# A change to a kernel

A Trainium2 kernel in Tile for eight cores. Each change is traced through the code before it is run; then its result is given, and at the end why.

## The inputs

From the reference program:

~~~python
kernel_name = 'mk_perceiver_d1_seqx_r4_191c13'
~~~

The reference program's inputs, by name, type and shape, before any split over the cores:

~~~text
x: bfloat16 [128, 32, 1024]
ctx_1024: bfloat16 [128, 257, 256]
mask_SxS2_ff0: bfloat16 [32, 257]
L0_attn_Lambda_ri: bfloat16 [64, 2]
L0_attn_p_ri: bfloat16 [64, 2]
L0_attn_q_ri: bfloat16 [64, 2]
L0_attn_Vc_ri: bfloat16 [64, 64, 2]
L0_attn_Ct_ri: bfloat16 [1, 64, 2]
L0_attn_Bp: bfloat16 [64, 1]
L0_attn_D: bfloat16 [1]
L0_attn_log_step: bfloat16 [1]
L0_ffn_A_w: bfloat16 [512, 1024]
L0_ffn_B_w: bfloat16 [1024, 512]
L0_ffn_Wq_w: bfloat16 [16, 1024]
L0_ffn_keys: bfloat16 [64, 16]
~~~

## The kernel

This version passes the check below.

~~~python
import numpy as np
import ml_dtypes
import concourse.bass as bass
import concourse.tile as tile
from concourse import mybir
from concourse.kernels.custom_comms.operand import DstId, get_peer_info, remote_transfer
from concourse.libnrt import PhysicalAddress
A = mybir.AluOpType
F = mybir.ActivationFunctionType
AX = mybir.AxisListType
f32 = mybir.dt.float32
bf16 = mybir.dt.bfloat16
PSUM = bass.MemoryType.PSUM
NB = 16
NT = 4
EPS = 1e-5
def input_shard_spec():
    c = ("core_a", "core_b", "hbm")
    return {"x": (c, None, None), "ctx_1024": (c, None, None)}
def _consts():
    p = np.arange(128)
    ident = np.eye(128)
    onehot = (np.arange(256)[None, :] % 32 == p[:, None] % 32).astype(float)
    col = np.arange(32)
    indk = np.zeros((128, 4, 2, 32))
    for bi in range(4):
        for h in range(2):
            indk[:, bi, h, :] = col[None, :] == (bi * 8 + h * 4 + p[:, None] // 32)
    cb = np.concatenate([ident, onehot, indk.reshape(128, 256), np.kron(np.eye(4), np.eye(32)[::-1])], axis=1)
    k = np.arange(1024)
    phi = np.pi * k / 1024
    cos2 = np.cos(phi).reshape(2, 512)
    sin2 = np.sin(phi).reshape(2, 512)
    cosn = np.repeat(cos2, 64, axis=0)
    sinn = np.repeat(sin2, 64, axis=0)
    kk = 128 * np.arange(8)[None, :] + p[:, None]
    cosc = np.cos(np.pi * kk / 1024)
    ph = 2 * np.pi * kk[:, None, :] * (np.arange(8)[None, :, None] + 0.5) / 1024
    er, ei = np.cos(ph), np.sin(ph)
    e = np.zeros((128, 2, 8, 2, 8))
    e[:, 0, :, 0, :] = er
    e[:, 0, :, 1, :] = -ei
    e[:, 1, :, 0, :] = ei
    e[:, 1, :, 1, :] = er
    ang = 2 * np.pi * np.outer(p, p) / 128
    dc = np.cos(ang) / 1024
    ds = -np.sin(ang) / 1024
    eye2 = np.zeros((128, 128))
    eye2[:64, :64] = np.eye(64)
    eye2[:64, 64:] = np.eye(64)
    tri = (p[:, None] < p[None, :]).astype(float)
    cf = np.concatenate([cosn, sinn, cosc, e.reshape(128, 256), dc, ds, eye2, tri], axis=1)
    return cb.astype(ml_dtypes.bfloat16), cf.astype(np.float32)
def kernel(tc, ins, outs):
    nc = tc.nc
    V, S, T, G = nc.vector, nc.scalar, nc.tensor, nc.gpsimd
    x, ctx, mask = ins["x"], ins["ctx_1024"], ins["mask_SxS2_ff0"]
    out = outs[0]
    cb_np, cf_np = _consts()
    cb_d = nc.inline_tensor(cb_np, name="const_b")
    cf_d = nc.inline_tensor(cf_np, name="const_f")
    from contextlib import ExitStack
    with ExitStack() as es:
        sb1 = es.enter_context(tc.tile_pool(name="sb1", bufs=1))
        sb2 = es.enter_context(tc.tile_pool(name="sb2", bufs=2))
        sb3 = es.enter_context(tc.tile_pool(name="sb3", bufs=3))
        psc = es.enter_context(tc.tile_pool(name="psc", bufs=2, space=PSUM))
        pmm = es.enter_context(tc.tile_pool(name="pmm", bufs=1, space=PSUM))
        pff = es.enter_context(tc.tile_pool(name="pff", bufs=1, space=PSUM))
        p1 = es.enter_context(tc.tile_pool(name="p1", bufs=1, space=PSUM))
        dr = es.enter_context(tc.tile_pool(name="dr", bufs=1, space=bass.MemoryType.DRAM))
        every = sb1.tile([128, 7, NT, 1024], bf16, name="every")
        xf = x[:, :, :].flatten_outer_dims()
        xt = [sb1.tile([128, 1024], bf16, name=f"x{t}") for t in range(NT)]
        cn = []
        def load_ctx(t, parts, extra=None):
            c = sb1.tile([128, 4, 2, 256], bf16, name=f"ctx{t}", tag="cx", bufs=3)
            cn.append(c)
            n = 4 // parts
            for i in range(parts):
                nc.sync.dma_start(
                    out=c[:, i * n:(i + 1) * n].rearrange("p b c f -> p b (c f)"),
                    in_=ctx[t * 4 + i * n:t * 4 + (i + 1) * n, 0:256, :].rearrange("b (p c) f -> p b (c f)", c=2))
                if extra is not None and i == 0:
                    nc.sync.dma_start(out=extra[:], in_=mask[:, :].unsqueeze(0).broadcast_to([4, 32, 257]))
        prm_b = sb1.tile([64, 6], bf16, name="prm_b")
        lam_b = sb1.tile([64, 2], bf16, name="lam_b")
        vc_b = sb1.tile([64, 64, 2], bf16, name="vc_b")
        bp_b = sb1.tile([64, 64], bf16, name="bp_b")
        ls_b = sb1.tile([64, 1], bf16, name="ls_b")
        d_b = sb1.tile([1, 1], bf16, name="d_b")
        cb = sb1.tile([128, 768], bf16, name="cb")
        cf = sb1.tile([128, 1800], f32, name="cf")
        warm = sb1.tile([1, 1], f32, name="warm")
        V.memset(warm[:], 0.0)
        S.activation(warm[:], warm[:], F.Exp)
        nhalf = sb1.tile([128, 1], f32, name="nhalf")
        V.memset(nhalf[:], -0.5)
        mrep = sb1.tile([128, 257], bf16, name="mrep")
        nc.sync.dma_start(out=xt[0][:], in_=xf[0:128, :])
        nc.sync.dma_start(out=cb[:], in_=cb_d[:, :])
        load_ctx(0, 4, mrep)
        nc.scalar.dma_start(out=vc_b[:], in_=ins["L0_attn_Vc_ri"][:, :, :])
        nc.scalar.dma_start(out=bp_b[:], in_=ins["L0_attn_Bp"][:, :].rearrange("n o -> o n").broadcast_to([64, 64]))
        nc.scalar.dma_start(out=prm_b[:, 0:2], in_=ins["L0_attn_Ct_ri"][0, :, :])
        nc.scalar.dma_start(out=prm_b[:, 2:4], in_=ins["L0_attn_q_ri"][:, :])
        nc.scalar.dma_start(out=prm_b[:, 4:6], in_=ins["L0_attn_p_ri"][:, :])
        nc.scalar.dma_start(out=lam_b[:], in_=ins["L0_attn_Lambda_ri"][:, :])
        nc.scalar.dma_start(out=ls_b[:], in_=ins["L0_attn_log_step"][:].unsqueeze(0).broadcast_to([64, 1]))
        ident = cb[:, 0:128]
        onehot = cb[:, 128:384]
        flip = cb[:, 640:768]
        indk = cb[:, 384:640].rearrange("p (b h c) -> p b h c", b=4, h=2)
        ctl = sb1.tile([NB, 256], bf16, name="ctl")
        nc.sync.dma_start(out=ctl[:], in_=ctx[:, 256, :])
        nc.sync.dma_start(out=cf[:], in_=cf_d[:, :])
        nc.sync.dma_start(out=d_b[:], in_=ins["L0_attn_D"][:].unsqueeze(0))
        v256 = sb1.tile([32, NT, 33], bf16, name="v256")
        V.memset(v256[:], 1.0)
        for t in range(NT):
            nc.sync.dma_start(
                out=v256[:, t, 0:32],
                in_=ctx[t * 4:t * 4 + 4, 256, :].rearrange("b (g d) -> b g d", d=32))
        a_n = sb1.tile([128, 4, 1024], bf16, name="a_n")
        b_n = sb1.tile([128, 8, 512], bf16, name="b_n")
        wq = sb1.tile([16, 1024], bf16, name="wq")
        ky = sb1.tile([64, 16], bf16, name="ky")
        nc.sync.dma_start(out=xt[1][:], in_=xf[128:256, :])
        load_ctx(1, 1)
        nc.sync.dma_start(out=a_n[:], in_=ins["L0_ffn_A_w"][:, :].rearrange("(j p) m -> p j m", p=128))
        nc.sync.dma_start(out=wq[:], in_=ins["L0_ffn_Wq_w"][:, :])
        nc.sync.dma_start(out=ky[:], in_=ins["L0_ffn_keys"][:, :])
        nc.sync.dma_start(out=b_n[:], in_=ins["L0_ffn_B_w"][:, :].rearrange("(j p) m -> p j m", p=128))
        for t in range(2, NT):
            nc.sync.dma_start(out=xt[t][:], in_=xf[t * 128:(t + 1) * 128, :])
            load_ctx(t, 1)
        v33 = [sb1.tile([128, 4, 2, 8, 33], bf16, name=f"v33_{t}") for t in range(2)]
        for t in range(2):
            V.memset(v33[t][:, :, :, :, 32:33], 1.0)
        ones = sb1.tile([128, 1], bf16, name="ones")
        V.memset(ones[:], 1.0)
        mz = sb1.tile([128, 32], bf16, name="mz")
        V.memset(mz[:], 0.0)
        mrows = [sb1.tile([128, 128], bf16, name=f"mrow{i}") for i in range(2)]
        for m in mrows:
            V.memset(m[:], 0.0)
        crow = sb1.tile([128, 1024], bf16, name="crow")
        V.memset(crow[:], 0.0)
        k256 = sb1.tile([128, 2, NB], bf16, name="k256")
        def tail_keys():
            V.tensor_copy(mz[0:32, :], mrep[0:32, 256:257].broadcast_to([32, 32]))
            ptl = p1.tile([128, 2, NB], bf16, name="ptl", tag="tr")
            for h in range(2):
                T.transpose(ptl[:, h], ctl[:, h * 128:(h + 1) * 128], ident[0:NB, 0:NB])
            V.tensor_copy(k256[:], ptl[:])
        kd = sb1.tile([128, NT, 4, 2, 32], bf16, name="kd")
        vd = sb1.tile([32, 2, 4, 8, 33], bf16, name="vd")
        def tails_k(t):
            for h in range(2):
                (V if t == 0 else G).tensor_tensor(
                    kd[:, t, :, h, :], indk[:, :, h, :],
                    k256[:, h, t * 4:t * 4 + 4].unsqueeze(2).broadcast_to([128, 4, 32]), A.mult)
        def tails_v(t):
            (V if t == 0 else G).tensor_tensor(
                vd[:, t % 2].rearrange("p b g e -> p (b g) e"),
                ident[0:32, 0:32].unsqueeze(2).broadcast_to([32, 32, 33]),
                v256[:, t, :].unsqueeze(1).broadcast_to([32, 32, 33]), A.mult)
        def rstd_of(mv, name, scale=1.0):
            ve = sb3.tile([128, 2], f32, name=name, tag="rstd")
            if scale == 1.0:
                V.tensor_scalar(ve[:, 0:1], mv[:, 1:2], EPS, None, A.add)
            else:
                V.tensor_scalar(ve[:, 0:1], mv[:, 1:2], EPS, scale, A.add, A.mult)
            G.tensor_tensor(ve[:, 1:2], ve[:, 0:1], nhalf[:], A.pow)
            return ve[:, 1:2]
        def stats(src, name):
            st = sb3.tile([128, 2, 6], f32, name=name + "s", tag="bst")
            for i in range(2):
                V.bn_stats(st[:, i], src[:, i * 512:(i + 1) * 512])
            mv = sb3.tile([128, 2], f32, name=name + "m", tag="bmv")
            V.bn_aggr(mv[:], st[:])
            return mv
        rcs = sb1.tile([128, 16, 8], f32, name="rcs")
        xp, qT, et, kT, ex, an, x1T = {}, {}, {}, {}, {}, {}, {}
        qs = {}
        def q_stats(t):
            mv = stats(xt[t], f"q{t}")
            rs = rstd_of(mv, f"qr{t}", 32.0)
            xp[t] = sb2.tile([128, 2, 4, 4, 32], bf16, name="xp", bufs=3)
            for h in range(2):
                (V if t == 0 else G).tensor_copy(xp[t][:, h], xt[t][:, h * 512:(h + 1) * 512].rearrange("p (g r d) -> p r g d", g=4, r=4))
            qs[t] = (mv, rs)
        def q_norm(t):
            mv, rs = qs[t]
            qn = sb2.tile([128, 1024], bf16, name="qn", bufs=1)
            V.tensor_scalar(qn[:], xp[t][:].rearrange("p h r g d -> p (h r g d)"), mv[:, 0:1], rs, A.subtract, A.mult)
            qs[t] = qn
        def q_trans(t):
            pq = p1.tile([128, 2, 4, 128], bf16, name="pq", tag="tr")
            qv = qs[t][:].rearrange("p (h r k) -> p h r k", h=2, r=4)
            for h in range(2):
                for r in range(4):
                    T.transpose(pq[:, h, r], qv[:, h, r], ident)
            qT[t] = sb2.tile([128, 2, 4, 128], bf16, name="qT")
            S.copy(qT[t][:], pq[:])
        def q_tail(t, safe=False):
            pe = p1.tile([32, 128], f32, name="pe", tag="tr")
            T.matmul(pe[:], lhsT=mz[:], rhs=onehot[:, 0:128], start=True, stop=False)
            for bi in range(4):
                for h in range(2):
                    T.matmul(pe[:].rearrange("p (r s) -> p r s", r=4), lhsT=kd[:, t, bi, h, :],
                             rhs=qT[t][:, h, :, bi * 32:bi * 32 + 32], start=False, stop=(bi == 3 and h == 1 and not safe))
            if safe:
                for bi in range(4):
                    T.matmul(pe[:], lhsT=place[:, 24 - 8 * bi:56 - 8 * bi], rhs=nmT[4 * t + bi][0:8, :], start=False,
                             stop=(bi == 3))
            et[t] = sb2.tile([32, 128], bf16, name="et")
            S.activation(et[t][:], pe[:], F.Exp)
        def keys(i):
            t, bi = divmod(i, 4)
            pk = p1.tile([128, 2, 256], bf16, name="pk", tag="tr")
            for h in range(2):
                for c in range(2):
                    T.transpose(pk[:, h, c * 128:(c + 1) * 128], cn[t][:, bi, c, h * 128:(h + 1) * 128], ident)
            kT[i] = sb2.tile([128, 2, 256], bf16, name="kT", bufs=3)
            (S.copy if 2 <= i < 5 else V.tensor_copy)(kT[i][:], pk[:])
        def vals(i):
            t, bi = divmod(i, 4)
            G.tensor_copy(v33[t % 2][:, bi, :, :, 0:32], cn[t][:, bi].rearrange("p c (g d) -> p c g d", d=32))
        pss = {}
        def scores(i, safe=False):
            t, bi = divmod(i, 4)
            ps = [psc.tile([128, 2, 2, 2, 128], f32, name="ps") for _ in range(2)]
            for c in range(2):
                for g in range(4):
                    lo = 32 * g
                    T.matmul(ps[g // 2][:, g % 2, :, c, :], lhsT=mrep[lo:lo + 32, c:256:2],
                             rhs=onehot[lo:lo + 32, :].rearrange("p (h k) -> p h k", h=2),
                             start=(c == 0), stop=False, skip_group_check=True)
            for c in range(2):
                for h in range(2):
                    for g in range(4):
                        lo = 32 * g
                        T.matmul(ps[g // 2][:, g % 2, h, c, :].rearrange("p (r s) -> p r s", r=4),
                                 lhsT=kT[i][lo:lo + 32, h, c * 128:(c + 1) * 128],
                                 rhs=qT[t][lo:lo + 32, h, :, bi * 32:bi * 32 + 32],
                                 start=False, stop=(c == 1 and h == 1 and not safe), skip_group_check=True)
            if safe:
                for c in range(2):
                    for h in range(2):
                        for g in range(4):
                            T.matmul(ps[g // 2][:, g % 2, h, c, :], lhsT=select[:, 4 * h + g, :], rhs=nmT[i][:],
                                     start=False, stop=(c == 1 and h == 1), skip_group_check=True)
            pss[i] = ps
        def expo(i, gp):
            e = sb3.tile([128, 2, 2, 2, 128], bf16, name="e", bufs=4)
            S.activation(e[:], pss[i][gp][:], F.Exp)
            ex[i, gp] = e
        nmT = {}
        place = select = None
        def max_setup():
            nonlocal place, select
            place = sb1.tile([8, 56], bf16, name="place")
            V.memset(place[:], 0.0)
            V.tensor_copy(place[:, 24:32], ident[0:8, 0:8])
            select = sb1.tile([128, 8, 128], bf16, name="select", tag="s4a")
            V.tensor_copy(select[:], ident[:, 0:8].unsqueeze(2).broadcast_to([128, 8, 128]))
        def maxes(i):
            t, bi = divmod(i, 4)
            qb = sb1.tile([128, 2, 4, 32], bf16, name="qb", tag="s4b")
            V.tensor_copy(qb[:], qT[t][:, :, :, bi * 32:bi * 32 + 32])
            m8 = sb1.tile([128, 8], f32, name="m8", tag="s4c")
            for h in range(2):
                for g in range(4):
                    lo = 32 * g
                    pm = p1.tile([128, 257], f32, name="pmax", tag="pv")
                    for c in range(2):
                        T.matmul(pm[:, c * 128:(c + 1) * 128], lhsT=onehot[lo:lo + 32, 0:128],
                                 rhs=mrep[lo:lo + 32, c:256:2], start=(c == 0), stop=False, skip_group_check=True)
                    T.matmul(pm[:, 256:257], lhsT=onehot[lo:lo + 32, 0:128], rhs=mrep[lo:lo + 32, 256:257],
                             start=False, stop=False, skip_group_check=True)
                    lq = qb[lo:lo + 32, h].rearrange("p r s -> p (r s)")
                    T.matmul(pm[:, 0:256], lhsT=lq, rhs=kT[i][lo:lo + 32, h, :], start=False, stop=False,
                             skip_group_check=True)
                    T.matmul(pm[:, 256:257], lhsT=lq, rhs=k256[lo:lo + 32, h, i:i + 1], start=False, stop=True,
                             skip_group_check=True)
                    V.tensor_reduce(m8[:, 4 * h + g:4 * h + g + 1], pm[:], AX.X, A.max)
            mb = sb1.tile([128, 8], bf16, name="m8b", tag="s4d")
            V.tensor_scalar(mb[:], m8[:], -1.0, None, A.mult)
            pt = p1.tile([8, 128], bf16, name="pmt", tag="tr")
            T.transpose(pt[:], mb[:], ident)
            nmT[i] = sb1.tile([128, 128], bf16, name=f"nmT{bi}", tag=f"nmT{bi}")
            V.memset(nmT[i][:], 0.0)
            V.tensor_copy(nmT[i][0:8, :], pt[:])
        pvs = {}
        def values(i, gp):
            t, bi = divmod(i, 4)
            if gp == 0:
                pv = pvs[i] = p1.tile([128, 8, 33], f32, name="pv", tag="pv")
                T.matmul(pv[:], lhsT=et[t][:], rhs=vd[:, t % 2, bi], start=True, stop=False, skip_group_check=True)
            pv = pvs[i]
            for g2 in range(2):
                for h in range(2):
                    g = h * 4 + gp * 2 + g2
                    for c in range(2):
                        T.matmul(pv[:, g, :], lhsT=ex[i, gp][:, g2, h, c, :], rhs=v33[t % 2][:, bi, c, g, :],
                                 start=False, stop=(gp == 1 and g2 == 1 and h == 1 and c == 1),
                                 skip_group_check=True)
            if gp == 0:
                return
            rc = rcs[:, i]
            V.reciprocal(rc, pv[:, :, 32])
            an[i] = sb1.tile([128, 8, 32], bf16, name=f"an{bi}", tag=f"an{bi}", bufs=2)
            V.tensor_tensor(an[i][:], pv[:, :, 0:32], rc.unsqueeze(2).broadcast_to([128, 8, 32]), A.mult)
        toep = sb1.tile([128, 1024], bf16, name="toep")
        def s4_gen():
            cosn, sinn = cf[:, 0:512], cf[:, 512:1024]
            cosc = cf[:, 1024:1032]
            ec = cf[:, 1032:1288].rearrange("p (o i) -> p o i", o=16)
            dc, ds = cf[:, 1288:1416], cf[:, 1416:1544]
            eye2 = cf[0:64, 1544:1672]
            tri = cf[:, 1672:1800]
            w = sb1.tile([64, 128], f32, name="s4w")
            G.tensor_tensor(w[:].rearrange("p (c j) -> p c j", c=2),
                            vc_b[:].rearrange("p j c -> p c j"),
                            bp_b[:].unsqueeze(1).broadcast_to([64, 2, 64]), A.mult)
            X = sb1.tile([64, 2, 2], f32, name="s4X")
            Y = sb1.tile([64, 2, 2], f32, name="s4Y")
            V.tensor_reduce(Y[:, 0, :], w[:].rearrange("p (c j) -> p c j", c=2), AX.X, A.add)
            G.tensor_copy(X[:], prm_b[:, 0:4].rearrange("p (a c) -> p a c", a=2))
            G.tensor_copy(Y[:, 1, :], prm_b[:, 4:6])
            prm = sb1.tile([64, 20], f32, name="prm")
            t1 = sb1.tile([64, 2, 2, 2], f32, name="s4t1")
            t2 = sb1.tile([64, 2, 2, 2], f32, name="s4t2")
            for i, tt in ((0, t1), (1, t2)):
                G.tensor_tensor(tt[:].rearrange("p a b c -> p a (b c)"),
                                X[:, :, i:i + 1].broadcast_to([64, 2, 4]),
                                Y[:].rearrange("p b c -> p (b c)").unsqueeze(1).broadcast_to([64, 2, 4]), A.mult)
            vm = prm[:, 0:16].rearrange("p (m a b c) -> p m a b c", m=2, a=2, b=2)
            G.tensor_tensor(vm[:, 0, :, :, 0], t1[:, :, :, 0], t2[:, :, :, 1], A.add)
            G.tensor_tensor(vm[:, 0, :, :, 1], t1[:, :, :, 1], t2[:, :, :, 0], A.subtract)
            G.tensor_copy(vm[:, 1, :, :, 0], vm[:, 0, :, :, 1])
            G.tensor_scalar(vm[:, 1, :, :, 1], vm[:, 0, :, :, 0], -1.0, None, A.mult)
            G.tensor_scalar(prm[:, 16:17], lam_b[:, 0:1], -1.0, None, A.mult)
            G.tensor_copy(prm[:, 17:18], lam_b[:, 1:2])
            ex = sb1.tile([64, 1], f32, name="s4ex")
            S.activation(ex[:], ls_b[:], F.Exp, scale=-1.0)
            G.tensor_scalar(prm[:, 18:19], ex[:], 2.0, None, A.mult)
            yield
            pp = pmm.tile([128, 19], f32, name="pp", tag="mm")
            T.matmul(pp[:], lhsT=eye2, rhs=prm[:, 0:19], start=True, stop=True)
            pm = sb1.tile([128, 19], f32, name="pm")
            V.tensor_copy(pm[:], pp[:])
            a = sb1.tile([128, 512], f32, name="s4a")
            b = sb1.tile([128, 512], f32, name="s4b")
            c = sb1.tile([128, 512], f32, name="s4c")
            d = sb1.tile([128, 512], f32, name="s4d")
            V.tensor_scalar(a[:], cosn, pm[:, 16:17], None, A.mult)
            V.tensor_scalar(c[:], cosn, pm[:, 17:18], None, A.mult)
            V.scalar_tensor_tensor(b[:], sinn, pm[:, 18:19], c[:], A.mult, A.subtract)
            yield
            V.tensor_tensor(c[:], a[:], a[:], A.mult)
            V.tensor_tensor(d[:], b[:], b[:], A.mult)
            V.tensor_tensor(d[:], d[:], c[:], A.add)
            for hf in (slice(0, 256), slice(256, 512)):
                yield
                V.reciprocal(c[:, hf], d[:, hf])
                V.tensor_tensor(a[:, hf], a[:, hf], c[:, hf], A.mult)
                V.tensor_tensor(b[:, hf], b[:, hf], c[:, hf], A.mult)
            yield
            ts = sb1.tile([128, 8, 8], f32, name="s4ts")
            for h in range(2):
                pt = (pmm if h else pff).tile([128, 4, 8], f32, name="pt", tag="mm" if h else "ff")
                lo = 64 * h
                for cc in range(4):
                    T.matmul(pt[:, cc, :], lhsT=a[lo:lo + 64, cc * 128:(cc + 1) * 128], rhs=pm[lo:lo + 64, 0:8],
                             start=(cc == 0), stop=False, skip_group_check=True)
                    T.matmul(pt[:, cc, :], lhsT=b[lo:lo + 64, cc * 128:(cc + 1) * 128], rhs=pm[lo:lo + 64, 8:16],
                             start=False, stop=(cc == 3), skip_group_check=True)
                V.tensor_copy(ts[:, h * 4:h * 4 + 4, :], pt[:])
            z = sb1.tile([128, 12, 8], f32, name="s4z")
            ar = sb1.tile([128, 2, 8], f32, name="s4ar")
            def tx(i):
                return ts[:, :, 2 * i:2 * i + 2].rearrange("p o c -> p c o")
            def both(v):
                return v.unsqueeze(1).broadcast_to([128, 2, 8])
            def m(o, p, q, op=A.mult):
                G.tensor_tensor(o, p, q, op)
            m(z[:, 0:2], tx(3), both(cosc))
            G.tensor_scalar(z[:, 0], z[:, 0], 1.0, None, A.add)
            m(z[:, 4:6], tx(1), both(ts[:, :, 4]))
            m(z[:, 6:8], tx(1), both(ts[:, :, 5]))
            m(z[:, 2:4], z[:, 0:2], z[:, 0:2])
            m(z[:, 8], z[:, 4], z[:, 7], A.subtract)
            m(z[:, 9], z[:, 5], z[:, 6], A.add)
            m(z[:, 2], z[:, 2], z[:, 3], A.add)
            m(z[:, 4:6], z[:, 8:10], both(z[:, 0]))
            V.reciprocal(z[:, 3], z[:, 2])
            m(z[:, 6:8], z[:, 8:10], both(z[:, 1]))
            m(z[:, 8], z[:, 4], z[:, 7], A.add)
            m(z[:, 9], z[:, 5], z[:, 6], A.subtract)
            m(z[:, 2], z[:, 3], cosc)
            m(z[:, 8:10], z[:, 8:10], both(z[:, 2]))
            m(ar[:], tx(0), z[:, 8:10], A.subtract)
            pb = sb1.tile([128, 16, 16], f32, name="s4pb")
            G.tensor_tensor(pb[:], ec, ar[:].rearrange("p a b -> p (a b)").unsqueeze(1).broadcast_to([128, 16, 16]),
                            A.mult)
            yield
            bs = sb1.tile([128, 16], f32, name="s4bs")
            V.tensor_reduce(bs[:], pb[:], AX.X, A.add)
            pkk = pmm.tile([128, 8], f32, name="pkk", tag="mm")
            T.matmul(pkk[:], lhsT=dc, rhs=bs[:, 0:8], start=True, stop=False)
            T.matmul(pkk[:], lhsT=ds, rhs=bs[:, 8:16], start=False, stop=True)
            ks = sb1.tile([128, 8], f32, name="ks")
            V.tensor_copy(ks[:], pkk[:])
            V.tensor_tensor(ks[0:1, 0:1], ks[0:1, 0:1], d_b[:], A.add)
            kb = sb1.tile([128, 8], bf16, name="kb")
            V.tensor_copy(kb[:], ks[:])
            kpad = dr.tile([1, 1536], bf16, name="kpad")
            zr = sb1.tile([1, 512], bf16, name="zr")
            G.memset(zr[:], 0.0)
            nc.sync.dma_start(out=kpad[:, 0:512], in_=zr[:])
            nc.sync.dma_start(out=kpad[0, 512:1536].rearrange("(p e) -> p e", e=8), in_=kb[:])
            base = kpad[:]
            hank = sb1.tile([128, 1024], bf16, name="hank", tag="s4d")
            for g in range(4):
                src = bass.AP(base.tensor, base.offset + 512 - 31 - 128 * g, [[1, 32], [1, 1024]])
                nc.sync.dma_start(out=hank[32 * g:32 * g + 32, :], in_=src)
            cs = sb1.tile([128, 4, 8], f32, name="cs")
            G.tensor_copy(cs[:, 0], kb[:])
            for j, st in enumerate((1, 2, 4)):
                G.tensor_copy(cs[:, j + 1, 0:st], cs[:, j, 0:st])
                G.tensor_tensor(cs[:, j + 1, st:8], cs[:, j, st:8], cs[:, j, 0:8 - st], A.add)
            yield
            pc = pmm.tile([128, 1], f32, name="pc", tag="mm")
            T.matmul(pc[:], lhsT=tri, rhs=cs[:, 3, 7:8], start=True, stop=True)
            cr = sb1.tile([128, 1], f32, name="cr")
            V.tensor_copy(cr[:], pc[:])
            crb = sb1.tile([128, 8], bf16, name="crb")
            V.tensor_scalar(crb[:], cs[:, 3], cr[:], None, A.add)
            nc.sync.dma_start(out=crow[0:1, :].rearrange("a (p e) -> a p e", e=8), in_=crb[:])
            for h in range(2):
                ph = pmm.tile([128, 512], f32, name="ph", tag="mm")
                T.matmul(ph[:], lhsT=flip, rhs=hank[:, h * 512:(h + 1) * 512], start=True, stop=True)
                (S.copy if h else V.tensor_copy)(toep[:, h * 512:(h + 1) * 512], ph[:])
        def conv(po, lhs, h, last=True, part=None):
            n = 0 if part != 1 else 1
            for hh in range(h + 1) if part is None else (part,):
                for r in range(4):
                    off = 512 * (h - hh) - 32 * r
                    if off >= 0:
                        o, w = po[:, :], toep[:, off:off + 512]
                    else:
                        o, w = po[:, -off:512], toep[:, 0:512 + off]
                    T.matmul(o, lhsT=lhs(hh, r), rhs=w, start=(n == 0), stop=(last and hh == h and r == 3),
                             skip_group_check=True)
                    n += 1
        aT = sb1.tile([128, 8, 512], bf16, name="aT")
        bT = sb1.tile([128, 4, 1024], bf16, name="bT")
        wT = sb1.tile([128, 8, 64], bf16, name="wT")
        def weights_gen():
            ac = a_n
            am = sb1.tile([128, 8], f32, name="am")
            for j in range(4):
                S.activation(aT[:, 2 * j:2 * j + 2, :].rearrange("p a b -> p (a b)"), a_n[:, j], F.Copy, scale=-1.0 / 1024, accum_out=am[:, j:j + 1])
            yield
            for j in range(4):
                V.tensor_scalar(ac[:, j], a_n[:, j], am[:, j:j + 1], None, A.add)
            yield
            for m2 in range(4):
                pw = pff.tile([128, 2, 4, 128], bf16, name="pw", tag="ff")
                for i in range(2):
                    for j in range(4):
                        T.transpose(pw[:, i, j], ac[:, j, (m2 * 2 + i) * 128:(m2 * 2 + i + 1) * 128], ident)
                S.copy(aT[:, m2 * 2:m2 * 2 + 2, :], pw[:].rearrange("p i j n -> p i (j n)"))
                yield
            pk = pff.tile([16, 64], bf16, name="pkey", tag="ff")
            T.transpose(pk[:], ky[:], ident[0:64, 0:64])
            kyT = sb1.tile([16, 64], bf16, name="kyT")
            V.tensor_copy(kyT[:], pk[:])
            wc = wq
            S.activation(wT[0:16].rearrange("p m e -> p (m e)"), wq[:, 0:512], F.Copy, scale=-1.0 / 1024, accum_out=am[0:16, 5:6])
            S.activation(wT[0:16].rearrange("p m e -> p (m e)"), wq[:, 512:1024], F.Copy, scale=-1.0 / 1024, accum_out=am[0:16, 6:7])
            V.tensor_tensor(am[0:16, 4:5], am[0:16, 5:6], am[0:16, 6:7], A.add)
            V.tensor_scalar(wc[:], wq[:], am[0:16, 4:5], None, A.add)
            yield
            pw = pff.tile([128, 8, 64], f32, name="pwt", tag="ff")
            for m in range(8):
                T.matmul(pw[:, m], lhsT=wc[:, m * 128:(m + 1) * 128], rhs=kyT[:], start=(m == 0), stop=(m == 7),
                         skip_group_check=True)
            V.tensor_copy(wT[:], pw[:])
            yield
            for n in range(4):
                pw = pff.tile([128, 8, 128], bf16, name="pw2", tag="ff")
                for j in range(8):
                    T.transpose(pw[:, j], b_n[:, j, n * 128:(n + 1) * 128], ident)
                S.mul(bT[:, n, :], pw[:].rearrange("p j n -> p (j n)"), 2.0)
                yield
        x2s, st2s = {}, {}
        def rest1(t):
            x1 = sb2.tile([128, 2, 4, 128], bf16, name="x1T")
            xv = xp[t][:].rearrange("p h r g d -> p h r (g d)")
            for h in range(2):
                px = pmm.tile([128, 4, 128], f32, name="px", tag="mm")
                for r in range(4):
                    T.matmul(px[:, r, :], lhsT=xv[:, h, r], rhs=ident, start=(r == 0), stop=False,
                             skip_group_check=True)
                for bi in range(4):
                    T.matmul(px[:, :, bi * 32:bi * 32 + 32],
                             lhsT=an[4 * t + bi][:, h * 4:h * 4 + 4, :],
                             rhs=ident.rearrange("p (r s) -> p r s", r=4), start=False, stop=(bi == 3),
                             skip_group_check=True)
                S.copy(x1[:, h], px[:])
                yield
            x1s = sb2.tile([128, 1024], bf16, name="x1s", bufs=2)
            st = sb3.tile([128, 2, 6], f32, name="c_st", tag="bst")
            for h in range(2):
                pi = pmm.tile([128, 512], f32, name="pi", tag="mm")
                pv_ = pi[:].rearrange("p (g r d) -> p r g d", g=4, r=4)
                for r in range(4):
                    T.matmul(pv_[:, r], lhsT=x1[:, h, r, :], rhs=ident.rearrange("p (g d) -> p g d", g=4),
                             start=(r == 0), stop=(r == 3), skip_group_check=True)
                S.copy(x1s[:, h * 512:(h + 1) * 512], pi[:])
                V.bn_stats(st[:, h], x1s[:, h * 512:(h + 1) * 512])
                if h == 0:
                    yield
            mv = sb3.tile([128, 2], f32, name="c_mv", tag="bmv")
            V.bn_aggr(mv[:], st[:])
            mb = sb2.tile([128, 1], bf16, name="mb")
            V.tensor_scalar(mb[:], mv[:, 0:1], -1.0, None, A.mult)
            rs = rstd_of(mv, f"cr{t}")
            yield
            x2 = x2s[t] = sb2.tile([128, 1024], bf16, name="x2", bufs=2)
            st2 = sb3.tile([128, 2, 6], f32, name="f_st", tag="bst2", bufs=2)
            for h in range(2):
                p = pmm.tile([128, 512], f32, name="po", tag="mm")
                conv(p, lambda hh, r: x1[:, hh, r, :], h, last=False, part=0)
                if h == 0:
                    mean_row(t, mb)
                yield
                if h == 1:
                    conv(p, lambda hh, r: x1[:, hh, r, :], h, last=False, part=1)
                T.matmul(p[:], lhsT=mrows[t % 2][:], rhs=crow[:, h * 512:(h + 1) * 512], start=False, stop=True,
                         skip_group_check=True)
                V.scalar_tensor_tensor(x2[:, h * 512:(h + 1) * 512], p[:], rs, x1s[:, h * 512:(h + 1) * 512],
                                       A.mult, A.add)
                V.bn_stats(st2[:, h], x2[:, h * 512:(h + 1) * 512])
                if h == 0:
                    yield
            st2s[t] = st2
        def mean_row(t, mb):
            pm_ = p1.tile([1, 128], f32, name="pmean", tag="tr")
            T.matmul(pm_[:], lhsT=mb[:], rhs=ident, start=True, stop=True)
            V.tensor_copy(mrows[t % 2][0:1, :], pm_[:])
        def rest2(t, send=None, store=None):
            x2 = x2s[t]
            u2T = sb2.tile([128, 8, 128], bf16, name="u2T", bufs=1)
            pu = pff.tile([128, 8, 128], bf16, name="pu", tag="ff")
            for m in range(8):
                T.transpose(pu[:, m], x2[:, m * 128:(m + 1) * 128], ident)
            S.copy(u2T[:, 0:4], pu[:, 0:4])
            V.tensor_copy(u2T[:, 4:8], pu[:, 4:8])
            mv2 = sb3.tile([128, 2], f32, name="f_mv", tag="bmv2", bufs=2)
            V.bn_aggr(mv2[:], st2s[t][:])
            rs2 = rstd_of(mv2, f"fr{t}")
            yield
            psr = pff.tile([128, 64], f32, name="psr", tag="ff")
            for m in range(8):
                T.matmul(psr[:], lhsT=u2T[:, m], rhs=wT[:, m], start=(m == 0), stop=(m == 7))
            s0 = sb2.tile([128, 64], f32, name="s0")
            V.tensor_copy(s0[:], psr[:])
            yield
            r8 = sb2.tile([128, 16], f32, name="r8")
            s1 = sb2.tile([128, 64], f32, name="s1")
            s2 = sb2.tile([128, 64], f32, name="s2")
            nm = sb2.tile([128, 4], f32, name="nm")
            V.max(r8[:, 0:8], s0[:])
            V.scalar_tensor_tensor(nm[:, 0:1], r8[:, 0:1], -1.0, rs2, A.mult, A.mult)
            eg = sb2.tile([128, 64], f32, name="eg")
            S.activation(eg[:], s0[:], F.Exp, bias=nm[:, 0:1], scale=rs2)
            V.match_replace(s1[:], r8[:, 0:8], s0[:], -3e38)
            V.max(r8[:, 8:16], s1[:])
            V.match_replace(s2[:], r8[:, 8:16], s1[:], -3e38)
            gt = sb2.tile([128, 64], f32, name="gt")
            V.scalar_tensor_tensor(gt[:], s2[:], -3e38, eg[:], A.is_le, A.mult, accum_out=nm[:, 1:2])
            V.reciprocal(nm[:, 2:3], nm[:, 1:2])
            V.tensor_tensor(nm[:, 3:4], nm[:, 2:3], rs2, A.mult)
            pz = pff.tile([128, 512], f32, name="pz", tag="ff")
            for m in range(4):
                T.matmul(pz[:], lhsT=u2T[:, m], rhs=aT[:, m], start=(m == 0), stop=False)
            yield
            for m in range(4, 8):
                T.matmul(pz[:], lhsT=u2T[:, m], rhs=aT[:, m], start=False, stop=(m == 7))
            zg = sb2.tile([128, 64, 8], bf16, name="zg")
            V.scalar_tensor_tensor(zg[:], pz[:].rearrange("p (e k) -> p e k", k=8), nm[:, 3:4],
                                   gt[:].unsqueeze(2).broadcast_to([128, 64, 8]), A.mult, A.mult)
            yield
            zf = zg[:].rearrange("p e k -> p (e k)")
            pzt = pff.tile([128, 4, 128], bf16, name="pzt", tag="ff")
            for n in range(4):
                T.transpose(pzt[:, n], zf[:, n * 128:(n + 1) * 128], ident)
            zT = sb2.tile([128, 4, 128], bf16, name="zT")
            V.tensor_copy(zT[:], pzt[:])
            yield
            o = sb2.tile([128, 1024], bf16, name="o")
            for h in range(2):
                pf = pff.tile([128, 512], f32, name="pf", tag="ff")
                for n in range(4):
                    T.matmul(pf[:], lhsT=zT[:, n], rhs=bT[:, n, h * 512:(h + 1) * 512], start=(n == 0), stop=(n == 3))
                V.tensor_tensor(o[:, h * 512:(h + 1) * 512], pf[:], x2[:, h * 512:(h + 1) * 512], A.add)
                if t == NT - 1 and store is not None:
                    send(t, o, h, NT - 1 + h)
                    store()
                yield
            if t < NT - 1 or store is None:
                send(t, o, slice(0, 2), t)
        of = out[:, :, :].flatten_outer_dims().rearrange("(r t p) (h f) -> t p r h f", r=8, p=128, h=2)
        late = []
        total = []
        flags = sb1.tile([128, 8, 1], f32, name="flags")
        redo = nc.dram_tensor("redo", [8, 128, NT * 1024], bf16, kind="Internal")
        phys = {}
        for k in range(128):
            pa = PhysicalAddress.from_phys(k)
            phys[pa.to_logical()] = pa
        with tc.collective(replica_groups=[list(range(8))], shared_outs=[every[:], flags[:], redo[:]], sems=NT + 3) as cc, \
                tc.manual_schedule():
            def send(t, o, h, k):
                cols = slice(0, 1024) if isinstance(h, slice) else slice(h * 512, (h + 1) * 512)
                pat = of[t].rearrange("p r h f -> p r (h f)")[:, :, cols]
                if k == 0:
                    cc.wait_entry_barrier(synchronizes=[every[:]])
                for arm in tc.SwitchCoreId([mybir.EngineType.Pool], n=128):
                    rank = arm.logical % 8
                    base = arm.logical - rank
                    if rank:
                        peer = get_peer_info(arm.pa, phys[base])
                        cc.remote_dma_fused([remote_transfer(
                            dst_ids=[DstId(rid=phys[base].rid, pnc=phys[base].pnc)],
                            dma_engine_mask=peer.peer_dma_mask, remote_sem=cc.sems[k].sem,
                            src=o[:, cols], dst=every[:, rank - 1, t, cols])])
                late.append((k, pat, o[:, cols], every[:, :, t, cols]))
            def store():
                while late:
                    k, pat, own, got = late.pop(0)
                    for arm in tc.SwitchCoreId([mybir.EngineType.Pool, mybir.EngineType.SP], n=128):
                        if arm.logical % 8 == 0:
                            inc = sum(get_peer_info(phys[arm.logical + q], arm.pa).peer_dma_mask.bit_count()
                                      for q in range(1, 8))
                            cc.wait_inc(cc.sems[k], inc, acquire=[got])
                            nc.sync.dma_start(out=pat[:, 0], in_=own)
                            nc.sync.dma_start(out=pat[:, 1:8], in_=got)
            def nxt(it):
                return next(it, None)
            s4 = s4_gen()
            wts = weights_gen()
            q_stats(0)
            q_norm(0)
            keys(0)
            nxt(s4)
            q_trans(0)
            vals(0)
            keys(1)
            vals(1)
            r1 = r2 = iter(())
            s4_at = {(0, 1), (0, 3), (1, 3), (2, 3), (3, 1), (3, 4), (5, 3), (6, 1)}
            def s4_step(i, p):
                if (i, p) in s4_at:
                    nxt(s4)
            for i in range(27):
                t, bi = divmod(i, 4)
                live = i < 16
                if live:
                    scores(i)
                s4_step(i, 1)
                nxt(r1)
                if live:
                    expo(i, 0)
                if i == 0:
                    tail_keys()
                    tails_k(0)
                    q_tail(0)
                    tails_v(0)
                if 1 < i + 1 < 16:
                    keys(i + 1)
                    vals(i + 1)
                if 4 <= i < 12:
                    nxt(wts)
                nxt(r2)
                if bi == 3 and t + 1 < NT:
                    q_trans(t + 1)
                if 1 <= i <= 16:
                    values(i - 1, 0)
                s4_step(i, 3)
                if bi == 1:
                    for _ in r1:
                        pass
                    r1 = rest1(t - 1) if 1 <= t <= 4 else iter(())
                nxt(r1)
                if live:
                    expo(i, 1)
                if 1 <= i <= 16:
                    values(i - 1, 1)
                if 4 <= i < 12:
                    nxt(wts)
                s4_step(i, 4)
                if bi == 1:
                    for _ in r2:
                        pass
                    r2 = rest2(t - 2, send, store) if 2 <= t <= 5 else iter(())
                nxt(r2)
                if bi == 0 and 0 < t < NT:
                    q_tail(t)
                if bi == (1 if t else 0) and t + 1 < NT:
                    q_stats(t + 1)
                if bi == 2 and t + 1 < NT:
                    q_norm(t + 1)
                if bi == 3 and t + 1 < NT:
                    tails_k(t + 1)
                    tails_v(t + 1)
                if i == 16:
                    c1 = sb1.tile([128, 128], f32, name="c1", tag="s4a")
                    c2 = sb1.tile([128, 128], f32, name="c2", tag="s4b")
                    bad = sb1.tile([128, 2], f32, name="bad")
                    rf = rcs[:].rearrange("p i g -> p (i g)")
                    V.tensor_scalar(c1[:], rf, 1e-15, None, A.is_ge)
                    V.scalar_tensor_tensor(c2[:], rf, 1e15, c1[:], A.is_le, A.mult, accum_out=bad[:, 0:1])
                    V.tensor_scalar(bad[:, 0:1], bad[:, 0:1], -1.0, 128.0, A.mult, A.add)
                    on = sb1.tile([128, 128], f32, name="on", tag="s4c")
                    V.memset(on[:], 1.0)
                if i == 17:
                    pb = p1.tile([128, 1], f32, name="pbad", tag="tr")
                    T.matmul(pb[:], lhsT=on[:], rhs=bad[:, 0:1], start=True, stop=True)
                    V.tensor_copy(bad[:, 1:2], pb[:])
                if i == 18:
                    inc = cc.remote_dma_broadcast_einops(flags[:], bad[:, 1:2], remote_sem=cc.sems[NT + 1],
                                                         repeat="R p f -> S p R f")
                    cc.wait_inc(cc.sems[NT + 1], inc, acquire=[flags[:]])
                if i == 22:
                    fm = sb1.tile([128, 1], f32, name="fm")
                    V.tensor_reduce(fm[:], flags[:].rearrange("p r f -> p (r f)"), AX.X, A.max)
                    fi = sb1.tile([128, 1], mybir.dt.int32, name="fi")
                    V.tensor_copy(fi[:], fm[:])
                if bi == 2:
                    store()
            for _ in r2:
                pass
            store()
            anybad = nc.values_load(fi[0:1, 0:1], min_val=0, max_val=16384)
            with tc.If(anybad > 0):
                max_setup()
                del cn[:]
                for t in range(NT):
                    load_ctx(t, 1)
                    q_stats(t)
                    q_norm(t)
                    q_trans(t)
                    tails_k(t)
                    tails_v(t)
                    for i in range(4 * t, 4 * t + 4):
                        keys(i)
                        maxes(i)
                    q_tail(t, True)
                    for i in range(4 * t, 4 * t + 4):
                        keys(i)
                        vals(i)
                        scores(i, True)
                        for gp in range(2):
                            expo(i, gp)
                        for gp in range(2):
                            values(i, gp)
                    for _ in rest1(t):
                        pass
                    def resend(t, o, h, k):
                        return cc.remote_dma_broadcast_einops(
                            redo[:, :, t * 1024:(t + 1) * 1024], o[:], remote_sem=cc.sems[NT + 2],
                            repeat="R p f -> S R p f")
                    o_t = []
                    for _ in rest2(t, lambda *a: o_t.append(a)):
                        pass
                    total.append(resend(*o_t[0]))
                cc.wait_inc(cc.sems[NT + 2], sum(total), acquire=[redo[:, :, :]])
                for t in range(NT):
                    nc.sync.dma_start(out=of[t].rearrange("p r h f -> p r (h f)"),
                                      in_=redo[:, :, t * 1024:(t + 1) * 1024].rearrange("r p f -> p r f"))
~~~

## The check

Each version is built for the chip and then run in the instruction-level simulator with its race detector on. The run must end, and the outputs must be finite and agree with the reference within bounds. A version can fail by a data race, a semaphore race, a deadlock, NaN or inf, wrong values, a read of memory that it has not written, or a refusal by the build. The simulator fills memory that was never written with NaN and refuses most reads of bytes that still belong to an earlier tile. Tile gives a tile its slot at its first write; tiles of one tag take their slots in the order in which the code first writes them, while other ready work may be reordered; a deadlock over slots is found when the kernel is built.

## Change 1, to the kernel above

~~~diff
--- before.py
+++ after.py
@@ -105,8 +105,8 @@
         nc.scalar.dma_start(out=prm_b[:, 0:2], in_=ins["L0_attn_Ct_ri"][0, :, :])
         nc.scalar.dma_start(out=prm_b[:, 2:4], in_=ins["L0_attn_q_ri"][:, :])
         nc.scalar.dma_start(out=prm_b[:, 4:6], in_=ins["L0_attn_p_ri"][:, :])
-        nc.scalar.dma_start(out=lam_b[:], in_=ins["L0_attn_Lambda_ri"][:, :])
-        nc.scalar.dma_start(out=ls_b[:], in_=ins["L0_attn_log_step"][:].unsqueeze(0).broadcast_to([64, 1]))
+        nc.gpsimd.dma_start(out=lam_b[:], in_=ins["L0_attn_Lambda_ri"][:, :])
+        nc.gpsimd.dma_start(out=ls_b[:], in_=ins["L0_attn_log_step"][:].unsqueeze(0).broadcast_to([64, 1]))
         ident = cb[:, 0:128]
         onehot = cb[:, 128:384]
         flip = cb[:, 640:768]
@@ -202,7 +202,7 @@
                 for r in range(4):
                     T.transpose(pq[:, h, r], qv[:, h, r], ident)
             qT[t] = sb2.tile([128, 2, 4, 128], bf16, name="qT")
-            S.copy(qT[t][:], pq[:])
+            (S.copy if t else V.tensor_copy)(qT[t][:], pq[:])
         def q_tail(t, safe=False):
             pe = p1.tile([32, 128], f32, name="pe", tag="tr")
             T.matmul(pe[:], lhsT=mz[:], rhs=onehot[:, 0:128], start=True, stop=False)
@@ -369,15 +369,15 @@
                 V.tensor_tensor(b[:, hf], b[:, hf], c[:, hf], A.mult)
             yield
             ts = sb1.tile([128, 8, 8], f32, name="s4ts")
-            for h in range(2):
-                pt = (pmm if h else pff).tile([128, 4, 8], f32, name="pt", tag="mm" if h else "ff")
-                lo = 64 * h
-                for cc in range(4):
-                    T.matmul(pt[:, cc, :], lhsT=a[lo:lo + 64, cc * 128:(cc + 1) * 128], rhs=pm[lo:lo + 64, 0:8],
-                             start=(cc == 0), stop=False, skip_group_check=True)
-                    T.matmul(pt[:, cc, :], lhsT=b[lo:lo + 64, cc * 128:(cc + 1) * 128], rhs=pm[lo:lo + 64, 8:16],
-                             start=False, stop=(cc == 3), skip_group_check=True)
-                V.tensor_copy(ts[:, h * 4:h * 4 + 4, :], pt[:])
+            pt = [pmm.tile([128, 4, 8], f32, name="pt0", tag="mm"), pff.tile([128, 4, 8], f32, name="pt1", tag="ff")]
+            for cc in range(4):
+                for ab, part in ((a, slice(0, 8)), (b, slice(8, 16))):
+                    for h in range(2):
+                        lo = 64 * h
+                        T.matmul(pt[h][:, cc, :], lhsT=ab[lo:lo + 64, cc * 128:(cc + 1) * 128], rhs=pm[lo:lo + 64, part],
+                                 start=(cc == 0 and ab is a), stop=(cc == 3 and ab is b), skip_group_check=True)
+            for h in range(2):
+                V.tensor_copy(ts[:, h * 4:h * 4 + 4, :], pt[h][:])
             z = sb1.tile([128, 12, 8], f32, name="s4z")
             ar = sb1.tile([128, 2, 8], f32, name="s4ar")
             def tx(i):
@@ -463,7 +463,7 @@
             am = sb1.tile([128, 8], f32, name="am")
             for j in range(4):
                 S.activation(aT[:, 2 * j:2 * j + 2, :].rearrange("p a b -> p (a b)"), a_n[:, j], F.Copy, scale=-1.0 / 1024, accum_out=am[:, j:j + 1])
-            yield
+                yield
             for j in range(4):
                 V.tensor_scalar(ac[:, j], a_n[:, j], am[:, j:j + 1], None, A.add)
             yield
@@ -491,10 +491,10 @@
             V.tensor_copy(wT[:], pw[:])
             yield
             for n in range(4):
-                pw = pff.tile([128, 8, 128], bf16, name="pw2", tag="ff")
+                pw = p1.tile([128, 8, 128], bf16, name="pw2", tag="tr")
                 for j in range(8):
                     T.transpose(pw[:, j], b_n[:, j, n * 128:(n + 1) * 128], ident)
-                S.mul(bT[:, n, :], pw[:].rearrange("p j n -> p (j n)"), 2.0)
+                V.tensor_scalar(bT[:, n, :], pw[:].rearrange("p j n -> p (j n)"), 2.0, None, A.mult)
                 yield
         x2s, st2s = {}, {}
         def rest1(t):
@@ -663,7 +663,7 @@
             keys(1)
             vals(1)
             r1 = r2 = iter(())
-            s4_at = {(0, 1), (0, 3), (1, 3), (2, 3), (3, 1), (3, 4), (5, 3), (6, 1)}
+            s4_at = {(0, 1), (0, 3), (1, 3), (2, 3), (3, 3), (4, 3), (6, 1), (6, 3)}
             def s4_step(i, p):
                 if (i, p) in s4_at:
                     nxt(s4)
@@ -672,19 +672,20 @@
                 live = i < 16
                 if live:
                     scores(i)
+                if i == 0:
+                    tail_keys()
+                    tails_k(0)
                 s4_step(i, 1)
                 nxt(r1)
                 if live:
                     expo(i, 0)
-                if i == 0:
-                    tail_keys()
-                    tails_k(0)
+                if i == 1:
                     q_tail(0)
                     tails_v(0)
                 if 1 < i + 1 < 16:
                     keys(i + 1)
                     vals(i + 1)
-                if 4 <= i < 12:
+                if 4 <= i < 13:
                     nxt(wts)
                 nxt(r2)
                 if bi == 3 and t + 1 < NT:
@@ -701,7 +702,7 @@
                     expo(i, 1)
                 if 1 <= i <= 16:
                     values(i - 1, 1)
-                if 4 <= i < 12:
+                if 4 <= i < 13:
                     nxt(wts)
                 s4_step(i, 4)
                 if bi == 1:
~~~

### Trace

1. The diff, in its order.
- `lam_b`, `ls_b`: their loads move from the ScalarE queue to the GpSimd queue; same SBUF tiles.
- `q_trans`: the copy of `pq` (PSUM, tag `tr`) to `qT[0]` goes to VectorE.
- `s4_gen`: `pt` becomes two live tiles, `pt[0]` in `mm` and `pt[1]` in `ff`, with the two row halves interleaved.
- `weights_gen`: a `yield` after each of the four activations.
- `pw2`: tag `ff` becomes `p1`/`tr`, and VectorE evacuates it with `tensor_scalar` into `bT`.
- `s4_at`: (3,1), (3,4), (5,3), (6,1) become (3,3), (4,3), (6,1), (6,3).
- `tail_keys`, `tails_k(0)` come before `s4_step(0,1)`; `q_tail(0)`, `tails_v(0)` move to i=1.
- `nxt(wts)` runs for i 4..12.

2. DMAs. Is a GpSimd queue legal here? The Trainium skill's DMA page lets plain copies be issued from GpSimd, and only transposes are barred. `x` and the other bf16 tiles are loaded from `ins` on sync, which cannot cast, so no cast hides here. `ls_b` repeats only its source; the destination `[64, 1]` names each element once. The readers are `G.tensor_scalar(prm[:, 16:17], lam_b...)`, `G.tensor_copy(prm[:, 17:18], ...)` and `S.activation(ex[:], ls_b[:] ...)`. Those reads of tracked tiles get waits on DMA completion. A Pool instruction waiting on a DMA issued earlier by Pool has its descriptors already made, so no cycle arises.

3. `qT[0]`. VectorE reads bf16 PSUM and writes bf16 SBUF, which is allowed for reads of any dtype. `tr` order at the start is pk(0), pq(0), pk(1). VectorE evacuates pk(0), then pq, then pk(1) in that order, matching PE order. Closed. In the redo branch t=0 uses the same copy.

4. `pt`. Two groups are open at once; do they share a bank? `pt[0]` is in `pmm`, `pt[1]` in `pff`: distinct one-bank slots. PSUM totals: `psc` 2 tiles of 128·8·4 = 4096 bytes, four banks; `pmm`, `pff` one each; `p1` has `tr` and `pv`. That makes eight, as before.
Flags: for h=0 and cc=0, part a has start=True and clears that bank's bits; part b at the same columns adds; cc=1 part a has start=False on clear bits and overwrites; b adds. The last, cc=3 with b, has stop=True. h=1 does the same in the other bank. `ab is a` compares tile objects, and `a`, `b` are the locals of `s4_gen`.
The interleaved row tiles 0-63 and 64-127 could run at once. The PSUM page warns of different row tiles in one bank; here each bank sees only one row tile. Earlier users of the banks were evacuated before the slots were handed over. `ts[:, 0:4]` comes from `pt[0]` and `ts[:, 4:8]` from `pt[1]`, the same halves as before.

5. `s4` trips. There are seven yields, so eight segments. The initial `nxt(s4)` runs segment 0; (0,1) runs 1 (`pp`), (0,3) runs 2, (1,3) runs 3, (2,3) runs 4, (3,3) runs 5 (`pt`), (4,3) runs 6 (`pkk`, `kpad`, `hank`), (6,1) runs 7 (`pc`, `ph`, `toep`). (6,3) finds the generator finished and `next(it, None)` returns None.

6. Is `toep` too late for the first `conv`? `rest1(0)` is made at i=5. Its trips are: i=5 `px` h=0; i=6 first `px` h=1; i=6 second `pi` h=0; i=7 first `pi` h=1 and stats; i=7 second `conv`. At i=6 `s4_step(i, 1)` stands before `nxt(r1)`, so `toep` is written before the `conv` of i=7. `crow` is also written in segment 7, and its reader is the i=8 trip. Closed.

7. Does segment 7 interrupt a held `mm` tile? Between the i=5 `px` trip and (6,1), `px` has been read by `S.copy(x1[:, h], px[:])` before the yield. The only `mm` tile held over a yield is `po`, first written at i=7. Segment 6 at i=4 precedes all `px`. No cycle.

8. `weights_gen` trips. Segments now number 4 + 1 + 4 + 1 + 1 + 4 = 15. Two calls per i from 4: activations at i=4 and 5; `tensor_scalar` at i=6 first; `aT` at i=6 second, 7 both, 8 first; `pkey` at 8 second; `pwt` at 9 first; `pw2` n=0 at 9 second; n=1,2 at 10; n=3 at 11 first. Eighteen calls cover it. Each activation writes its own column of `am`, and all four exist before the `tensor_scalar` trip. The scratch `aT` is overwritten only afterwards.

9. `rest2(0)` is made near the end of i=9, after both `wts` calls. Trips: `pu` at i=9; `psr` at i=10 mid, reading `wT` written at i=9; first half of `pz` at i=10 end, reading `aT` from i≤8; second half at i=11 mid; `pzt` at i=11 end; `pf` at i=12 mid, reading `bT`, whose n=3 part came at i=11 first.
The `pz` tile holds `ff` from i=10 end to i=11 mid. The n=3 trip falls exactly between these. With tag `ff` it would wait on `pz` while PE stood ahead of `pz`'s second half. With `tag="tr"` it does not touch `ff`. Closed by the tag.

10. Is any `tr` tile open over a `pw2` trip? `ptl`, `pq`, `pe`, `pk`, `pmean` are each read within the same call that writes them. `pw2` is 8·128·2 = 2048 bytes, one bank, like `pq`. `V.tensor_scalar(..., 2.0, None, A.mult)` reads bf16 PSUM and writes bf16 SBUF: legal, and exact doubling.

11. The tails. At i=0 `tail_keys` reads `mrep` and `ctl`, both loaded, and `tails_k(0)` follows the copy into `k256`. At i=1, `q_tail(0)` and `tails_v(0)` come after `expo(1, 0)` and before `values(0, 0)`, which reads `et[0]` and `vd[:, 0]`. So both are written first.
Cycle check: `et` waits in ScalarE's queue behind `expo(1,0)`, which needs `scores(1)`. Those need the two `ps` slots, freed by `expo(0,0)` and `expo(0,1)` in i=0. `e` has four buffers: (0,0), (0,1), (1,0) are live, and (1,1) is the fourth. `qT` has two buffers, and `qT[1]` comes only at i=3. No cycle.

12. VectorE at i=0: `tail_keys` before segment 1's copy of `pp`. `pp` waits on `prm`, made on GpSimd and ScalarE from loads; nothing there needs a later VectorE result, since the reduce into `Y` was in segment 0. Closed.

13. Weighing. No fault was found. The riskiest new access is the `pw2` trip at i=11 inside the life of `pz`; `tag="tr"` closes it. Next is the later `toep`, closed by `s4_step(i, 1)` at i=6 before the `conv` of i=7. The forecast is that the version passes.

Verdict before the run: it passes the check (chance of passing: 91 in 100).

### Result

The version passed the check.

## Why change 1 passed

A near version deadlocked:

~~~text
concourse.bass_interp.DeadlockException: Deadlock detected!
Tile pw2_1394 (needed by I-1395, InstMatmult from kernel.py::496) is waiting for a slot of tag 'ff' of pool 'pff' (bufs=1); all of that tag's slots are held by pz_1337.
If the tiles on a line above must be live at the same time, raise bufs= for their tag or give some of them another tag.
Core 0, ins I-1396, InstMatmult from kernel.py::496 deadlocked waiting for instruction I-1395, InstMatmult from kernel.py::496 to start in instruction I-1396
Core 0, ins I-1397, InstMatmult from kernel.py::496 deadlocked waiting for instruction I-1395, InstMatmult from kernel.py::496 to start in instruction I-1397
[cut]
~~~

From that version to this one:

~~~diff
--- before.py
+++ after.py
@@ -492,5 +492,5 @@
             yield
             for n in range(4):
-                pw = pff.tile([128, 8, 128], bf16, name="pw2", tag="ff")
+                pw = p1.tile([128, 8, 128], bf16, name="pw2", tag="tr")
                 for j in range(8):
                     T.transpose(pw[:, j], b_n[:, j, n * 128:(n + 1) * 128], ident)
~~~

The place most likely to break was the fourth `pw2` trip. With `yield` now inside the activation loop, `weights_gen` has 15 segments. Two calls per trip from i=4 put `pw2` n=0 at i=9, n=1 and n=2 at i=10, and n=3 at the first call of i=11. `rest2(0)` writes the first half of `pz` at the end of i=10 and the second half after that first call of i=11. So n=3 comes while `pz` is unread.

The line that keeps it right is `pw = p1.tile([128, 8, 128], bf16, name="pw2", tag="tr")`. The near version differs only there, and its message says it: `pw2_1394` waits for a slot of `'ff'` with `bufs=1`, held by `pz_1337`. The code shows the cycle: the `pw2` transposes stand before `pz`'s second-half matmuls on TensorE, and `pz` is released only after `zg` reads it. A `tr` tile is read in the call that writes it, so none spans that trip.

The kernel before the change kept `ff` for `pw2`. One `yield` after all four activations gave 12 segments, and the last `pw2` came at i=9, before `rest2(0)` began.

The rule comes from the message and the code.

The trace in hindsight. One detail of step 2 is false: not all the other bf16 tiles are loaded on sync, since `vc_b`, `bp_b` and `prm_b` come through `nc.scalar.dma_start`, as `lam_b` and `ls_b` did before the change. That queue cannot cast either, so the step's conclusion stands. Step 9 decided it: it placed n=3 at i=11 between the halves of `pz` and named the wait that `ff` would have caused, which the near version's message confirms. Step 8's 15 segments and 18 calls recount correctly, as do step 5's eight `s4` segments and step 6's order of `toep` before the i=7 `conv`. The pass settles, for the simulator, the two live `pt` tiles, the later `toep`, and the moved `q_tail(0)`. It settles nothing about the chip. No step rests on left-out lines.

To carry over. When added `yield` lines delay a generator that shares a one-slot tag with another generator, recount the trips and check whether a new tile falls between the first write and last read of the other's tile.
